# A change to a kernel

A Trainium2 kernel in raw Bass. Each change is traced through the code before it is run; then its result is given, and at the end why.

## The inputs

From the reference program:

~~~python
kernel_name = 'mk_prb_d1_jaxref_r4_0d889c'
_drawn_inputs = setup_inputs
def setup_inputs(seed: int=0):
    np.random.seed(seed)
    _w = jnp.asarray
    def _L0_attn_setup():
        import jax, jax.numpy as jnp
        import numpy as np
        B, S, E, H = (2, 512, 512, 16)
        NOPE, ROPE, VD = (128, 64, 128)
        QH = NOPE + ROPE
        LORA = 128
        ROPE_THETA = 10000.0
        EPS = 1e-06
        def _rope(xp, cos, sin):
            d2 = xp.shape[-1] // 2
            x1, x2 = (xp[..., :d2], xp[..., d2:])
            return jnp.concatenate([x1 * cos - x2 * sin, x2 * cos + x1 * sin], axis=-1)
        key = jax.random.key(seed)
        ks = jax.random.split(key, 5)
        sd = lambda n: 1.0 / np.sqrt(n)
        return {'x': jax.random.normal(ks[0], (B, S, E), jnp.float32), 'wq': jax.random.normal(ks[1], (E, H * QH), jnp.float32) * sd(E), 'wkv_a': jax.random.normal(ks[2], (E, LORA + ROPE), jnp.float32) * sd(E), 'wkv_b': jax.random.normal(ks[3], (LORA, H * (NOPE + VD)), jnp.float32) * sd(LORA), 'wo': jax.random.normal(ks[4], (H * VD, E), jnp.float32) * sd(H * VD), 'kv_norm_scale': jnp.ones((LORA,), jnp.float32)}
    _L0_attn_in = _L0_attn_setup()
    def _L0_ffn_setup():
        import math
        import jax, jax.numpy as jnp
        import numpy as np
        DIM = 512
        RANK = 8
        B, T = (4, 1024)
        def _orthogonal(key, n):
            a = jax.random.normal(key, (n, n), dtype=jnp.float32)
            q, r = jnp.linalg.qr(a)
            q = q * jnp.sign(jnp.diagonal(r))[None, :]
            return q
        key = jax.random.key(seed)
        kx, kf = jax.random.split(key)
        x = jax.random.normal(kx, (B, T, DIM), dtype=jnp.float32)
        fkeys = jax.random.split(kf, RANK)
        factors = jnp.stack([_orthogonal(fkeys[r], DIM) * (r + 1) ** (-0.5) for r in range(RANK)])
        bias = jnp.zeros((DIM,), dtype=jnp.float32)
        return {'x': x, 'factors': factors, 'bias': bias}
    _L0_ffn_in = _L0_ffn_setup()
    _d = {'L0_attn_x': _L0_attn_in['x'], 'L0_attn_wq': _L0_attn_in['wq'], 'L0_attn_wkv_a': _L0_attn_in['wkv_a'], 'L0_attn_wkv_b': _L0_attn_in['wkv_b'], 'L0_attn_wo': _L0_attn_in['wo'], 'L0_attn_kv_norm_scale': _L0_attn_in['kv_norm_scale'], 'L0_ffn_factors': _L0_ffn_in['factors'], 'L0_ffn_bias': _L0_ffn_in['bias']}
    _x0 = _d['L0_attn_x']
    _d['L0_attn_x'] = jax.random.normal(jax.random.fold_in(jax.random.key(seed), 1), (1, 2048, 512), dtype=_x0.dtype)
    del _x0
    return _d
def setup_inputs(seed=0):
    import zlib
    import numpy as np
    out = dict(_drawn_inputs(seed))
    spreads = {'L0_attn_kv_norm_scale': (1.0, 0.2), 'L0_ffn_bias': (0.0, 0.1)}
    factors = {}
    for name, (base, spread) in spreads.items():
        noise = np.random.default_rng([zlib.crc32(name.encode()), seed]).standard_normal(out[name].shape)
        drawn = base * np.exp(spread * noise) if base else spread * noise
        out[name] = jnp.asarray(drawn.astype(out[name].dtype))
    for name, factor in factors.items():
        out[name] = (out[name] * factor).astype(out[name].dtype)
    return out
~~~

## The kernel

This version passes the check below. Parts that the changes do not touch are left out, as marked.

~~~python
from contextlib import ExitStack
import numpy as np
import concourse.bass as bass
from concourse import mybir
F32, F32R = mybir.dt.float32, mybir.dt.float32r
F16, BF16 = mybir.dt.float16, mybir.dt.bfloat16
ALU = mybir.AluOpType
ACT = mybir.ActivationFunctionType
AX_X = mybir.AxisListType.X
P = 128
S, E, H = 2048, 512, 16
NOPE, ROPE, VD, LORA, RANK = 128, 64, 128, 128, 8
QH, HALF = NOPE + ROPE, ROPE // 2
CH = 512
NT, NC, KE, QT = S // P, S // CH, E // P, CH // P
NP = NT // 2
SCALE = QH ** -0.5
# ... lines 18 to 23 stand in the diff
I32 = mybir.dt.int32
NF = RANK * KE
ORDER = (3, 2, 1, 0)
NU = NC * H
FFN = tuple(range(NT // 2, NT)) + tuple(range(QT, 2 * QT)) + tuple(range(QT))
SBANKS, OB, MB = 4, 4, 5
MBANKS = 3
NEX, NST = 4, 8
def chunk(i):
    return ORDER[i // H]
def pieces(c, r):
    w = [CH] * c + [(r + 1) * P]
    if c and r == 0:
        w[c - 1:] = [CH - P, 2 * P]
    return [(sum(w[:p]), n) for p, n in enumerate(w)]
FIRST = [sum(QT * (chunk(m) + 1) for m in range(i)) for i in range(NU + 1)]
# ... lines 40 to 45 stand in the diff
def pe_at(e):
    return (e - 1, 0) if e % H == 0 else (e - 2, 3)
def value_tiles(i, r):
    if not 1 <= i <= NU:
# ... lines 50 to 54 left out
def fills(i, r):
    out = []
    if r == 0:
# ... lines 58 to 71 stand in the diff
            out.append(("sqf", 0))
        if i // H == NC - 1 and i + 1 < NU and (i + 1) % H:
            out.append(("parts", i + 1))
# ... lines 75 to 79 left out
    if r == 1:
        if i % 2 == 0 and i + 2 < H:
            out += [("nrm", i + 2), ("wpe", i + 2)]
        if i == 0:
# ... lines 84 to 90 stand in the diff
        if i % 2 and i + 3 < H:
            out.append(("sqp", i + 3))
    if r == 2 and i % 2 == 0 and i + 2 < H:
        out.append(("wpe_low", i + 2))
# ... lines 95 to 99 left out
    if r == 2:
        if 1 <= i <= H:
            out.append(("wvo", i - 1))
        if i + 2 < H:
            out.append(("wabs", i + 2))
        if i + 1 < NU and (i + 1) % H == 0:
            out.append(("parts", i + 1))
# ... lines 107 to 112 stand in the diff
            out.append(("sv", i + 3))
    if i == 0:
        out += [("bias", n) for n in range(2 * QT) if min((n + 1) // 3, 2) == r]
    for k in range(2, NC):
# ... lines 117 to 123 stand in the diff
        if t < NT:
# ... lines 125 to 136 stand in the diff
            pre.append(("pe", 0))
        if t == NT + 2:
            pre.append(("q", 0))
    body = [k for i in range(NU + 2) for r in range(QT) for k in fills(i, r) if k[0] in IN_BANKS]
    return pre, body
def build(nc, x, wq, wkv_a, wkv_b, wo, kvs, factors, bias, rope_t, rope_n, out):
    ctx = ExitStack()
    with ctx:
        def sb(name, shape, dt):
            return ctx.enter_context(nc.sbuf_tensor(name, shape, dt))
# ... lines 147 to 152 left out
        xT = sb("xT", [P, 2, KE, CH], F16)
        acc = sb("acc", [P, 2, QT, E], F32)
        st = sb("st", [P, NST, QT, 2, P], F16)
        ex = sb("ex", [P, NEX, CH], F32)
# ... lines 157 to 178 stand in the diff
        rot = sb("rot", [P, 2, CH], F32)
        junk = sb("junk", [P, CH], BF16)
# ... lines 181 to 184 left out
        tsum = sb("tsum", [P, 2, QT], F32)
        rden = sb("rden", [P, 2, QT], F32)
        ident = sb("ident", [P, P], F32)
        cmask = sb("cmask", [P, CH], BF16)
        eps = sb("eps", [P, 3], F32)
# ... lines 190 to 195 left out
        ps = ctx.enter_context(nc.psum_tensor("ps", [P, 8, CH], F32))
        q = sb("q", [P, 2, 3, CH], F16)
        with ExitStack() as stage_one:
            bias_sb = stage_one.enter_context(nc.sbuf_tensor("bias_all", [P, E], F32))
            ropen = stage_one.enter_context(nc.sbuf_tensor("ropen", [P, NT, 3, HALF], F32))
# ... lines 201 to 208 stand in the diff
            fsum, fland = [region[:, 1, n, :, :, :].rearrange("p a k n -> p (a k n)").bitcast(F32).rearrange(
                "p (k n) -> p k n", k=KE) for n in range(2)]
        pT = sb("pT", [P, 2, 2 * NT, CH], F16)
        acc_st = st[:, :, :, :, :].rearrange("p s t a n -> p (s t a n)").bitcast(F32).rearrange(
            "p (c t n) -> p c t n", c=2, t=QT)
        wa_f = vH[:, :, :].rearrange("p t n -> p (t n)").bitcast(F32)[:, 0:KE * QH].rearrange(
            "p (k n) -> p k n", k=KE)
# ... lines 216 to 236 stand in the diff
        names += [f"d_pT{n}" for n in range(NST)]
        z = {n: ctx.enter_context(nc.semaphore("s_" + n)) for n in names}
# ... lines 239 to 244 left out
        def f(ap):
            return ap.bitcast(F32)
        def bank(key):
            return ps[:, bank_of[use[key]], :]
        def by4(ap):
            return ap.rearrange("p (k n) -> p k n", k=KE)
# ... lines 251 to 271 left out
        def kv_cols(m):
            return slice(0 if m < H else P, 2 * P if m >= 3 else P)
        block = ctx.enter_context(nc.Block())
        @block.tensor
        def _(e):
            def three(o, a, b, first=True, last=True):
                e.matmul(o, a[0], b[0], start=first, stop=False)
                e.matmul(o, a[0], b[1], start=False, stop=False)
                return e.matmul(o, a[1], b[0], start=False, stop=last)
# ... lines 281 to 288 left out
            def wq_transpose(h):
                b = free_bank(("tq", h))
                e.wait_ge(z[f"d_wq{h % 2}"], 16 * (h // 2 + 1))
                for k4 in range(KE):
                    ins = e.transpose(b[:, k4 * P:(k4 + 1) * P], wsq[:, h % 2, k4, :], ident[:, :])
                ins.then_inc(z["p_tq"], 1)
            def kv_transpose(m):
                b = free_bank(("tkv", m))
                if m < H:
                    e.wait_ge(z["g_sk"], m // 2 + 1)
                    ins = e.transpose(b[:, 0:P], wsk[:, m % 2, :], ident[:, :])
                if m >= 3:
                    e.wait_ge(z["g_sv"], m - 2)
                    ins = e.transpose(b[:, P:2 * P], wsv[:, :], ident[:, :])
                ins.then_inc(z["p_tkv"], 1)
            def norm(key, ready, columns):
                b = free_bank(key)
                for name in ready:
                    e.wait_ge(z[name], count(key))
                e.matmul(b[:, 0:columns.shape[-1]], ones[:, :], columns, start=True, stop=True).then_inc(
                    z["p_" + key[0]], 1)
            def w_abs(h):
                b = free_bank(("wabs", h))
                e.wait_ge(z["v_tq"], h + 1)
                e.wait_ge(z["v_tkv"], h + 1)
                for k4 in range(KE):
                    cols = slice(k4 * P, (k4 + 1) * P)
                    ins = three(b[:, cols], [wX[:, a, cols] for a in range(2)], [wKV[:, a, 0:P] for a in range(2)])
# ... lines 317 to 323 stand in the diff
            def transpose_x(t):
                b = free_bank(("xt", t))
                e.wait_ge(z["a_xn"], t + 1)
                for k4 in range(KE):
                    ins = e.transpose(b[:, k4 * P:(k4 + 1) * P], xn[:, t % 2, k4 * P:(k4 + 1) * P], ident[:, :])
                ins.then_inc(z["p_xt"], 1)
            def latent_product(t):
# ... lines 331 to 336 left out
                for k4 in range(KE):
                    ins = three(latent_bank(t // 2)[:, t % 2, :], [x_tile(t, a)[:, k4, :] for a in range(2)],
# ... lines 339 to 403 left out
            def values(i, part):
# ... lines 405 to 408 left out
                elif part.start == 0:
                    last = [k for k, b in zip(pre_uses, bank_of) if b == OB][-1]
                    e.wait_ge(z["v_" + last[0]], count(last))
                    e.wait_ge(z["v_vL"], NP)
                for j in part:
# ... lines 414 to 418 left out
                    ins = three(ps[:, OB, n0:], [vH[:, j, :], vL[:, j, :]],
                                [pT[:, i % 2, 2 * j + a, n0:] for a in range(2)], j == 0, j == tiles - 1)
                if part.stop == tiles:
                    ins.then_inc(z["p_pv"], 1)
            def head_output(n):
                i, t = divmod(n, QT)
                b = free_bank(("out", n))
# ... lines 426 to 435 stand in the diff
                elif kind == "pe":
                    q_rope(n)
                elif kind == "pv":
# ... lines 439 to 447 left out
                elif kind == "wabs":
                    w_abs(n)
                elif kind == "ffn":
                    ffn(n)
                elif kind == "nrm":
# ... lines 453 to 458 stand in the diff
                if t < NT:
# ... lines 460 to 472 stand in the diff
                    q_rope(0)
# ... lines 474 to 485 left out
        def _(e):
            def normalize(t):
# ... lines 488 to 490 left out
                e.activation(xn[:, t % 2, :], x_in(t), ACT.Identity, bias=rstd[:, 2, t:t + 1],
                             scale=rstd[:, 1, t:t + 1]).then_inc(z["a_xn"], 1)
# ... lines 493 to 535 left out
            def squares(kind, i):
                w, at, total, load, loads = {
# ... lines 538 to 548 left out
            def factor_squares():
                e.wait_ge(z["g_fac"], NF - KE)
                for kind in ("sqp", "sq0", "sq1", "sqk"):
                    e.wait_ge(z["a_" + kind], 2)
                square_sum(fsum.rearrange("p k n -> p (k n)"), 0, nrf[:, :]).then_inc(z["a_sqf"], 1)
            def w_pe(i):
                e.wait_ge(z["v_tau"], i // 2 + 1)
                if i:
# ... lines 557 to 569 stand in the diff
            def rope_parts(i):
                e.wait_ge(z["g_rot"], i // 2 + 1)
                if i >= 2:
                    e.wait_ge(z["p_s"], FIRST[i - 1])
                e.activation(q[:, i % 2, 2, :], rot[:, 0, :], ACT.Copy).then_inc(z["a_parts"], 1)
            def exps(i, r, p):
# ... lines 576 to 583 left out
                e.activation(ex[:, n % NEX, 0:keys], s_bank(n)[:, 0:keys], ACT.Exp,
                             bias=nm[:, (i * QT + r) % 4:(i * QT + r) % 4 + 1], scale=scales[:, pair(i), 2:3],
                             accum_out=ssum[:, i % 2, r, p:p + 1]).then_inc(z["a_exp"], 1)
            def high_parts(i, r, p):
# ... lines 588 to 592 left out
                e.activation(stage(n, keys)[:, :, 0, :], ex[:, n % NEX, 0:keys].rearrange("p (t n) -> p t n", n=P),
                             ACT.Copy).then_inc(z["a_pH"], 1)
            def read_output(i):
# ... lines 596 to 602 stand in the diff
                elif kind == "parts":
                    rope_parts(n)
                elif kind == "pv":
# ... lines 606 to 609 left out
                elif kind == "wpe":
                    w_pe(n)
                elif kind == "nf":
# ... lines 613 to 618 stand in the diff
                e.wait_ge(z["v_fsc"], 1)
                e.activation(ff[:, 0, :, :], fsum, ACT.Identity, bias=eps[:, 2:3], scale=fsc[:, 1:2]).then_inc(
                    z["a_ff"], 1)
            e.wait_ge(z["g_zero"], 1)
            e.activation(ssq[:, 0, 0:1], eps[:, 0:1], ACT.Sqrt, bias=eps[:, 0:1])
            e.wait_ge(z["g_const"], 1)
# ... lines 625 to 665 left out
            for i in range(NU + 2):
                for r in range(QT):
                    last = chunk(i) if i < NU else -1
                    for p in range(last + 1):
                        exps(i, r, p)
                        if p:
# ... lines 672 to 683 stand in the diff
            def norm_stats(p2):
                e.wait_ge(z[f"d_x{p2 % 2}"], 16 * (p2 // 2 + 1))
                for t in range(2 * p2, 2 * p2 + 2):
                    ins = e.bn_stats(stats[:, t, :], x_in(t))
                ins.then_inc(z["v_bn"], 1)
                e.wait_ge(z["v_bn"], p2 + 1)
                for t in range(2 * p2, 2 * p2 + 2):
                    ins = e.bn_aggr(mv[:, t, :], stats[:, t, :])
# ... lines 692 to 699 left out
            def root(y, n):
                return e.tensor_scalar(y.bitcast(I32), n.bitcast(I32), -0.5, ROOT, ALU.mult, ALU.add)
            def fourth_root(y, n):
                return e.tensor_scalar(y.bitcast(I32), n.bitcast(I32), 0.25, FOURTH, ALU.mult, ALU.add)
            def row_powers(i):
# ... lines 705 to 710 left out
                e.tensor_tensor(nrm[:, 3:4], rows[:, 1:2], rows[:, 1:2], ALU.mult).then_inc(z["v_r8"], 1)
            def scale_pair(i):
                t, sc = tot[:, i // 2, :], scales[:, i // 2, :]
                b = bank(("nrm", i))
                e.wait_ge(z["p_nrm"], i // 2 + 1)
                e.tensor_reduce(t[:, 0:1], b[:, 0:3], AX_X, ALU.add)
                e.tensor_tensor(t[:, 1:2], b[:, 3:4], tiny[:, :], ALU.max).then_inc(z["v_nrm"], 1)
# ... lines 718 to 736 stand in the diff
                e.wait_ge(z["v_na"], 1)
                e.tensor_scalar(lat[:, 4:5], lat[:, 0:1], (KS / RS) ** 2, None, ALU.mult)
                root(lat[:, 3:4], lat[:, 0:1]).then_inc(z["v_aroot"], 1)
# ... lines 740 to 744 left out
            def scale_factors():
                e.wait_ge(z["p_nf"], 1)
                e.tensor_tensor(fsc[:, 1:2], bank(("nf", 0))[:, 0:1], tiny[:, :], ALU.max).then_inc(z["v_nf"], 1)
# ... lines 748 to 754 left out
                e.wait_ge(z["a_ff"], 1)
                e.scalar_tensor_tensor(out=ff[:, 1, :, :], in0=fsum, scalar=fsc[:, 1:2], in1=ff[:, 0, :, :],
                                       op0=ALU.mult, op1=ALU.subtract).then_inc(z["v_ff"], 1)
            def wq_transpose(h):
                b = bank(("tq", h))
# ... lines 760 to 800 stand in the diff
                    z["v_xt"], 1)
            def latent(p2):
# ... lines 803 to 814 left out
                for a in range(2):
                    ins = e.tensor_tensor(ktmp[:, :, a, :], halves[:, :, 1 - a, :], ropen[:, ts, 1 + a, :], ALU.mult)
                ins.then_inc(z["v_kva"], 1)
                e.wait_ge(z["v_kva"], p2 + 1)
                for d in (1, 0):
                    ins = e.tensor_tensor(turned[:, :, :, d, :], turned[:, :, :, 0, :], ktmp, ALU.add)
# ... lines 821 to 839 left out
                e.scalar_tensor_tensor(out=a, in0=bank(("ffn", n)), scalar=fsc[:, 2:3], in1=a, op0=ALU.mult,
                                       op1=ALU.add).then_inc(z["v_ffn"], 1)
# ... lines 842 to 854 left out
                e.tensor_tensor(rot[ROPE:P, 1, :], b[0:ROPE, :], tab[ROPE:P, 1, :], ALU.mult).then_inc(z["v_pe"], 1)
# ... lines 856 to 868 left out
            def row_max(i, r):
# ... lines 870 to 879 left out
                if i < H and r == 0:
                    e.wait_ge(z["v_scale"], i // 2 + 1)
                e.scalar_tensor_tensor(out=nm[:, R % 4:R % 4 + 1], in0=m, scalar=scales[:, pair(i), 3:4], in1=head[:, 0:1],
                                       op0=ALU.mult, op1=ALU.add).then_inc(z["v_nm"], 1)
            def denominators(i):
                c = chunk(i)
                s = ssum[:, i % 2, :, 0:c + 1]
# ... lines 887 to 896 stand in the diff
                a = acc[:, k % 2, t, :]
                if i % H == 0 and k >= 2:
                    e.wait_ge(z["g_bias"], k * QT + t + 1)
# ... lines 900 to 907 left out
            def fill(kind, n):
# ... lines 909 to 926 left out
                elif kind == "ffn":
                    ffn(n)
                elif kind == "r8":
# ... lines 930 to 935 stand in the diff
            norm_scale(0)
            norm_stats(1)
            norm_scale(1)
            for t in range(NT + 4):
# ... lines 940 to 946 left out
                if t == 1:
                    e.wait_ge(z["a_wa"], 1)
                    e.scalar_tensor_tensor(out=wa[:, 1, :, :], in0=wa_f, scalar=lat[:, 0:1], in1=wa[:, 0, :, :],
                                           op0=ALU.mult, op1=ALU.subtract).then_inc(z["v_wa"], 1)
                if t == 4:
# ... lines 952 to 964 stand in the diff
                    w_pe(0)
# ... lines 966 to 987 left out
        def _(e):
# ... lines 989 to 998 left out
                e.tensor_tensor(fsum[:, k4, :], fsum[:, k4, :], fland[:, n, :], ALU.add).then_inc(z["g_fac"], 1)
# ... lines 1000 to 1008 left out
                e.tensor_tensor(a, a, biasb if n < 2 * QT else wso[:, :], ALU.add).then_inc(z["g_bias"], 1)
            def scale_keys(i):
# ... lines 1011 to 1014 left out
                e.tensor_tensor(w, w, scl[:, 0:1].broadcast_to([P, 2 * P]), ALU.mult).then_inc(z["g_sk"], 1)
            def scale_values(m):
                e.wait_ge(z["v_scl"], 1)
# ... lines 1018 to 1027 stand in the diff
            def rope_parts(i):
                e.wait_ge(z["a_parts"], i + 1)
                if i == 0:
                    e.wait_ge(z["g_rot"], 1)
# ... lines 1032 to 1067 left out
            for i in range(NU + 1):
                for r in range(QT):
# ... lines 1070 to 1072 left out
                    for kind, n in fills(i, r):
                        if kind == "sk":
# ... lines 1075 to 1082 stand in the diff
                            rope_parts(n)
                        elif kind == "bias":
                            add_bias(n)
        @block.sync
        def _(e):
# ... lines 1088 to 1101 left out
            def load_wk(m):
                if m >= 2:
                    e.wait_ge(z["p_tkv"], m - 1)
                    e.wait_ge(z["a_sqk"], m // 2)
                e.dma_start(wsk[:, m % 2, :], wkv_b[:, m * 2 * P:m * 2 * P + P]).then_inc(z[f"d_wk{m % 2}"], 16)
            def load_wv(m):
                if m > 3:
                    e.wait_ge(z["p_tkv"], m)
# ... lines 1110 to 1116 stand in the diff
                    e.wait_ge(z["v_wpe"], i // 2)
                for half in range(2):
                    for b in range(2):
                        at, src = (2 * half + b) * HALF, (i + b) * QH + NOPE + half * HALF
                        e.dma_start(wsp[:, :, at:at + HALF], wqv[:, :, src:src + HALF]).then_inc(z["d_wp"], 16)
            def load_factor(i):
# ... lines 1123 to 1128 left out
                if i >= KE + 4:
                    e.wait_ge(z["g_fac"], i - KE - 3)
                e.dma_start(fland[:, n, :], src).then_inc(z[f"d_f{n}"], 16)
            def load_table(c):
                e.dma_start(tab[:, :, :], rope_t[:, :, c * CH:(c + 1) * CH]).then_inc(z["d_tab"], 16)
            def store_abs(h):
                e.wait_ge(z["v_wabs"], h + 1)
# ... lines 1136 to 1142 stand in the diff
            def load_abs(i):
                if i < H + 2:
                    e.wait_ge(z[f"d_sA{i % 2}"], 16 * (H // 2))
                e.wait_ge(z["p_q"], i - 1)
                e.dma_start(wA[:, i % 2, :, :], wA_d[i % H]).then_inc(z[f"d_lA{i % 2}"], 16)
            def load_vo(i):
# ... lines 1149 to 1155 stand in the diff
                e.wait_ge(z["p_pe"], i // 2)
                e.dma_start(wP[:, :, :], wP_d[i % H // 2]).then_inc(z["d_lP"], 16)
# ... lines 1158 to 1230 left out
            for i in range(NU + 2):
                k, h = divmod(i, H)
                for r in range(QT):
# ... lines 1234 to 1262 left out
                    if r == 1 and h == H - 3 and k + 1 < NC:
                        e.wait_ge(z["v_pe"], (k + 1) * H // 2)
                        load_table(ORDER[k + 1])
                    if r == 0 and h == H - 2 and k + 1 < NC:
                        load_chunk(k + 1)
# ... lines 1268 to 1274 stand in the diff
                    if h == 1 and k >= 1:
# ... lines 1276 to 1302 left out
    ins = [nc.dram_tensor(n + "_in", a.shape, F32, kind="ExternalInput").ap() for n, a in arrays.items()]
# ... lines 1304 to 1307 left out
~~~

## The check

Each version is built for the chip and then run in the instruction-level simulator with its race detector on. The run must end, and the outputs must be finite and agree with the reference within bounds. A version can fail by a data race, a semaphore race, a deadlock, NaN or inf, wrong values, a read of memory that it has not written, or a refusal by the build. The simulator fills memory that was never written with NaN and refuses most reads of bytes that still belong to an earlier tile. The race detector takes semaphore waits and drains, with what follows from them, as order. Queue order serves between TensorE's matmuls and transposes, except in the row-tile case below; on another engine it does not order a compute instruction's write after an earlier compute instruction's read, whatever the distance. It also counts as data races, when nothing orders them, two engines on one PSUM bank and 32-partition quadrant, reads included; two matmuls from different row tiles of one tiling mode into one bank and quadrant; and two Pool instructions in which different Q7 cores both read or both write the same 16 partitions, the cores being counted from each operand's start partition. A wait on an engine's compute instruction covers its earlier compute instructions. Most reads of SBUF or PSUM bytes last written under another tensor's name are refused, padding included.

## Change 1, to the kernel above

~~~diff
--- before.py
+++ after.py
@@ -18,6 +18,7 @@
 NEG = -1.0e30
 XS, VS, KS, WS, PS, BACK = 2.0 ** 10, 2.0 ** 12, 2.0 ** 8, 2.0 ** 15, 2.0 ** 15, 2.0 ** -14
 RS = XS * WS * BACK
+LOW = 2.0 ** 11
 HEADROOM = float(np.log(PS))
 TINY = 1.0e-30
 ROOT, FOURTH = float(0x5F3759DF), float(0x2FA00000)
@@ -40,6 +41,8 @@
 PIECES = FIRST[NU]
 def piece(i, r, p):
     return FIRST[i] + r * (chunk(i) + 1) + p
+def shrink(c):
+    return 2.0 ** -(24 + (0, 1, 2, 2)[c])
 def rows_done(R):
     i, r = divmod(R, QT)
     return piece(i, r, chunk(i)) + 1
@@ -58,14 +61,14 @@
         if i + 1 < NU:
             out.append(("q", i + 1))
         if 1 <= i <= H:
-            out += [("wo", i - 1), ("wo_low", i - 1)]
+            out.append(("sqv", i - 1))
     if i == NU - 1:
         out += [("out", (i - 2) * QT + t) for t in range(QT) if r == 3]
     elif 2 <= i:
         out.append(("out", (i - 2) * QT + r))
     if r == 0:
-        if i + 2 <= H + 2:
-            out.append(("tkv", i + 2))
+        if 1 <= i <= H:
+            out.append(("nv", i - 1))
         if i % 2 == 0 and i + 2 < H:
             out += [("sqk", i + 2), ("r8", i + 2)]
         if i == 0:
@@ -84,7 +87,11 @@
             out.append(("nf", 0))
         if i + 2 < H:
             out.append(("tq", i + 2))
-        if 1 <= i <= NU:
+        if i + 2 <= H + 2:
+            out.append(("tkv", i + 2))
+        if 1 <= i <= H:
+            out += [("wo", i - 1), ("wo_low", i - 1)]
+        if H <= i <= NU:
             out.append(("den", i - 1))
         if i // H < NC - 1 and i + 1 < NU and (i + 1) % H:
             out.append(("parts", i + 1))
@@ -107,6 +114,12 @@
         if i % 2 and i + 3 < H:
             out.append(("sq0", i + 3))
     if r == 3:
+        if 1 <= i < H:
+            out.append(("den", i - 1))
+        if 1 <= i <= H:
+            out.append(("ws", i - 1))
+        if i < H:
+            out.append(("sqo", i))
         if i % 2 and i + 3 < H:
             out += [("sk", i + 3), ("sq1", i + 3)]
         if 4 <= i + 3 <= H + 2:
@@ -117,7 +130,7 @@
         if i == k * H + 1:
             out.append(("bias", k * QT + r))
     return out
-IN_BANKS = ("q", "pe", "tkv", "wvo", "tq", "wabs", "out", "ffn", "nrm", "nf")
+IN_BANKS = ("q", "pe", "tkv", "wvo", "tq", "wabs", "out", "ffn", "nrm", "nf", "nv")
 def bank_order():
     pre = []
     for t in range(NT + 4):
@@ -125,12 +138,12 @@
             pre.append(("xt", t))
         if t == 0:
             pre.append(("na", 0))
-        if t in (5, 9):
-            pre += [("tq", t // 4 - 1), ("tkv", t // 4 - 1)]
         if t == 7:
             pre.append(("nrm", 0))
         if t in (8, 11):
-            pre.append(("wabs", t // 3 - 2))
+            pre += [("tq", t // 3 - 2), ("tkv", t // 3 - 2)]
+        if t in (10, 13):
+            pre.append(("wabs", t // 3 - 3))
         if t % 2 == 1 and 0 <= t // 2 - 2 < NP:
             pre.append(("kT", t // 2 - 2))
         if t == NT + 1:
@@ -157,22 +170,28 @@
         wA = sb("wA", [P, 2, 2, E], F16)
         wP = sb("wP", [P, 2, E], F16)
         wa = sb("wa", [P, 2, KE, QH], F16)
-        wX = sb("wX", [P, 2, E], F32R)
-        wKV = sb("wKV", [P, 2, 2 * P], F32R)
+        wX = sb("wX", [P, 2, E], F16)
+        wKV = sb("wKV", [P, 2, 2 * P], F16)
         wsq = sb("wsq", [P, 2, KE, P], F32)
         wso = sb("wso", [P, E], F32)
         wsp = sb("wsp", [P, KE, P], F32)
         wsk = sb("wsk", [P, 2, P], F32)
         wsv = sb("wsv", [P, P], F32)
         sqr = sb("sqr", [P, KE * CH], BF16)
+        sqs = sb("sqs", [P, E + P], BF16)
         nrm = sb("nrm", [P, 4], F32)
         rows = sb("rows", [P, 2], F32)
         nra = sb("nra", [P, 1], F32)
         nrf = sb("nrf", [P, 1], F32)
         lat = sb("lat", [P, 5], F32)
         fsc = sb("fsc", [P, 4], F32)
-        tot = sb("tot", [P, H // 2, 6], F32)
-        scales = sb("scales", [P, H // 2, 4], F32)
+        tot = sb("tot", [P, H // 2, 8], F32)
+        scales = sb("scales", [P, H // 2, 5], F32)
+        nv = sb("nv", [P, 2], F32)
+        vtot = sb("vtot", [P, H, 6], F32)
+        vsc = sb("vsc", [P, H, 3], F32)
+        rtmp = sb("rtmp", [P, 2, QT], F32)
+        oS = sb("oS", [P, CH], F32)
         ones = sb("ones", [P, P], F32)
         tiny = sb("tiny", [P, 1], F32)
         tab = sb("tab", [P, 2, CH], F32)
@@ -201,8 +220,9 @@
             kt_sb = stage_one.enter_context(nc.sbuf_tensor("kt", [P, 2, 2, 2 * P], F32))
             biasb = bias_sb[:, :]
             kt = [kt_sb[:, n, :, :] for n in range(2)]
-        wV = sb("wV", [P, 2, 2, E], F32R)
-        oT = sb("oT", [P, 2, CH], F32R)
+        wV = sb("wV", [P, 2, 3, E], F16)
+        oT = sb("oT", [P, 2, CH], F16)
+        gap = sb("gap", [P, 2 * E], F32)
         with nc.sbuf_tensor("early", [P, 2, 4, 2, KE, CH], F16) as region:
             early = [region[:, 0, 0, :, :, :], region[:, 0, 1, :, :, :], region[:, 1, 3, :, :, :]]
             ff = region[:, 1, 2, :, :, :]
@@ -216,21 +236,22 @@
         xn = rot
         ktmp = junk[:, 2 * P:4 * P].bitcast(F32).rearrange("p (t a n) -> p t a n", t=2, a=2)
         wA_d = nc.dram_tensor("w_abs", [H, P, 2, E], F16).ap()
-        wV_d = nc.dram_tensor("w_vo", [H, P, 2, E], F32).ap()
+        wV_d = nc.dram_tensor("w_vo", [H, P, 3, E], F16).ap()
         wP_d = nc.dram_tensor("w_pe", [H // 2, P, 2, E], F16).ap()
         xT_d = nc.dram_tensor("x_t", [NC - 1, P, 2 * KE, CH], F16).ap()
         ff_d = nc.dram_tensor("f_sum", [P, 2 * KE, CH], F16).ap()
         names = [
             "p_tq", "p_tkv", "p_wabs", "p_wvo", "p_xt", "p_kva", "p_kT", "p_ffn", "p_pe", "p_q", "p_out",
-            "p_s", "p_pv", "p_na", "p_nf", "p_nrm",
-            "a_sqa", "a_sqp", "a_sq0", "a_sq1", "a_sqk", "a_sqf", "a_wa", "a_sd", "a_xn", "a_xt", "a_sq", "a_rms", "a_kk", "a_vH", "a_kT", "a_ff", "a_wpe", "a_wo",
+            "p_s", "p_pv", "p_na", "p_nf", "p_nrm", "p_nv",
+            "a_sqv", "a_sqo", "a_ws", "a_oS", "a_sqa", "a_sqp", "a_sq0", "a_sq1", "a_sqk", "a_sqf", "a_wa", "a_sd", "a_xn", "a_xt", "a_sq", "a_rms", "a_kk", "a_vH", "a_kT", "a_ff", "a_wpe", "a_wo",
             "a_q", "a_parts", "a_o", "a_exp", "a_pH",
             "v_wa", "v_bn", "v_var", "v_rstd", "v_nmr", "v_xt", "v_rr", "v_kva", "v_kk", "v_vL",
             "v_kT", "v_ff", "v_scl", "v_na", "v_aroot", "v_froot", "v_lat", "v_nf", "v_fsc", "v_r4", "v_r8", "v_nrm",
+            "v_nv", "v_vroot", "v_vw", "v_vinv", "v_vsc", "v_w2", "v_rd",
             "v_fourth", "v_prod", "v_root", "v_inv", "v_tau", "v_scale", "v_tq_hi", "v_tq", "v_tkv_hi", "v_tkv", "v_wabs_hi", "v_wabs", "v_wvo_hi",
-            "v_wvo", "v_wpe", "v_q", "v_pe",
+            "v_wvo", "v_wpe", "v_wo", "v_q", "v_pe",
             "v_rm", "v_nm", "v_ffn", "v_ts", "v_den", "v_o", "v_out", "v_max",
-            "g_zero", "g_const", "g_sk", "g_sv", "g_wo", "g_fac", "g_bias", "g_rot", "g_parts", "g_pL",
+            "g_zero", "g_const", "g_sk", "g_sv", "g_fac", "g_bias", "g_rot", "g_parts", "g_pL",
             "d_wq0", "d_wq1", "d_wo", "d_wp", "d_wk0", "d_wk1", "d_wv", "d_scl", "d_tab", "d_x0", "d_x1", "d_w", "d_wa", "d_bias",
             "d_ropen", "d_f0", "d_f1", "d_f2", "d_f3", "d_xTs", "d_ffs", "d_ff", "d_bias2", "d_acc", "d_xT", "d_out",
             "d_sA0", "d_sA1", "d_sV0", "d_sV1", "d_sP", "d_lA0", "d_lA1", "d_lV0", "d_lV1", "d_lP"]
@@ -317,7 +338,7 @@
                 ins.then_inc(z["p_wabs"], 1)
             def w_vo(h):
                 b = free_bank(("wvo", h))
-                e.wait_ge(z["g_wo"], h + 1)
+                e.wait_ge(z["v_wo"], h + 1)
                 e.wait_ge(z["v_tkv"], h + 4)
                 three(b, [wKV[:, a, P:2 * P] for a in range(2)], [wV[:, h % 2, a, :] for a in range(2)]).then_inc(
                     z["p_wvo"], 1)
@@ -426,10 +447,13 @@
                 e.wait_ge(z["v_o"], i + 1)
                 if i < H:
                     e.wait_ge(z["v_wvo"], i + 1)
+                    e.wait_ge(z["a_ws"], i + 1)
                 else:
                     e.wait_ge(z[f"d_lV{i % 2}"], 16 * ((i - H) // 2 + 1))
-                three(b, [oT[:, a, t * P:(t + 1) * P] for a in range(2)],
-                      [wV[:, i % 2, a, :] for a in range(2)]).then_inc(z["p_out"], 1)
+                o = [oT[:, a, t * P:(t + 1) * P] for a in range(2)]
+                e.matmul(b, o[0], wV[:, i % 2, 0, :], start=True, stop=False)
+                e.matmul(b, o[0], wV[:, i % 2, 1, :], start=False, stop=False)
+                e.matmul(b, o[1], wV[:, i % 2, 2, :], start=False, stop=True).then_inc(z["p_out"], 1)
             def fill(kind, n):
                 if kind == "q":
                     q_latent(n)
@@ -453,6 +477,8 @@
                     norm((kind, n), ("a_sqp", "a_sq0", "a_sq1", "v_r8"), nrm[:, :])
                 elif kind == "nf":
                     norm((kind, n), ("a_sqf",), nrf[:, :])
+                elif kind == "nv":
+                    norm((kind, n), ("a_sqv", "a_sqo"), nv[:, :])
             e.wait_ge(z["g_const"], 1)
             for t in range(NT + 4):
                 p = t // 2
@@ -460,13 +486,13 @@
                     transpose_x(t)
                 if t == 0:
                     norm(("na", 0), ("a_sqa",), nra[:, :])
-                if t in (5, 9):
-                    wq_transpose(t // 4 - 1)
-                    kv_transpose(t // 4 - 1)
                 if t == 7:
                     norm(("nrm", 0), ("a_sqp", "a_sq0", "a_sq1", "v_r8"), nrm[:, :])
                 if t in (8, 11):
-                    w_abs(t // 3 - 2)
+                    wq_transpose(t // 3 - 2)
+                    kv_transpose(t // 3 - 2)
+                if t in (10, 13):
+                    w_abs(t // 3 - 3)
                 if t % 2 == 1 and 0 <= p - 2 < NP:
                     keys(p - 2)
                 if t == NT + 1:
@@ -557,13 +583,28 @@
                     e.wait_ge(z["p_pe"], i // 2)
                     e.wait_ge(z["d_sP"], 16 * (i // 2))
                 e.activation(by4(wP[:, 0, :]), wsp[:, :, :], ACT.Identity, bias=eps[:, 2:3],
-                             scale=scales[:, i // 2, 1:2]).then_inc(z["a_wpe"], 1)
+                             scale=scales[:, i // 2, 4:5]).then_inc(z["a_wpe"], 1)
             def w_o(h):
                 e.wait_ge(z["d_wo"], 16 * (h + 1))
                 if h >= 2:
                     e.wait_ge(z["p_out"], (h - 1) * QT)
                     e.wait_ge(z[f"d_sV{h % 2}"], 16 * (h // 2))
-                e.activation(wV[:, h % 2, 0, :], wso[:, :], ACT.Copy).then_inc(z["a_wo"], 1)
+                e.wait_ge(z["v_vw"], h + 1)
+                e.activation(wV[:, h % 2, 0, :], wso[:, :], ACT.Identity, bias=eps[:, 2:3],
+                             scale=vsc[:, h, 1:2]).then_inc(z["a_wo"], 1)
+            def value_squares(kind, h):
+                w, at, n, load, loads = {"sqo": (wso[:, :], 0, E, "d_wo", 16),
+                                         "sqv": (wsv[:, :], E, P, "g_sv", 1)}[kind]
+                e.wait_ge(z[load], loads * (h + 1))
+                if h:
+                    e.wait_ge(z["p_nv"], h)
+                    e.wait_ge(z["a_" + kind], h)
+                at0 = 0 if kind == "sqv" else 1
+                e.activation(sqs[:, at:at + n], w, ACT.Square, accum_out=nv[:, at0:at0 + 1]).then_inc(
+                    z["a_" + kind], 1)
+            def w_vo_small(h):
+                e.wait_ge(z["v_wvo_hi"], h + 1)
+                e.activation(wV[:, h % 2, 2, :], wV[:, h % 2, 0, :], ACT.Copy, scale=1.0 / LOW).then_inc(z["a_ws"], 1)
             def q_latent(i):
                 e.wait_ge(z["p_q"], i + 1)
                 e.activation(q[:, i % 2, 0, :], bank(("q", i)), ACT.Copy, scale=BACK).then_inc(z["a_q"], 1)
@@ -596,7 +637,10 @@
                 e.wait_ge(z["p_pv"], i + 1)
                 if i:
                     e.wait_ge(z["p_out"], i * QT)
-                e.activation(oT[:, 0, :], ps[:, OB, :], ACT.Copy).then_inc(z["a_o"], 1)
+                    e.wait_ge(z["v_o"], i)
+                e.activation(oT[:, 0, :], ps[:, OB, :], ACT.Copy, scale=shrink(chunk(i))).then_inc(z["a_o"], 1)
+                e.wait_ge(z["a_o"], i + 1)
+                e.activation(oS[:, :], oT[:, 0, :], ACT.Copy, scale=LOW).then_inc(z["a_oS"], 1)
             def fill(kind, n):
                 if kind == "q":
                     q_latent(n)
@@ -613,6 +657,10 @@
                     factors_high()
                 elif kind in ("sqp", "sq0", "sq1", "sqk"):
                     squares(kind, n)
+                elif kind in ("sqo", "sqv"):
+                    value_squares(kind, n)
+                elif kind == "ws":
+                    w_vo_small(n)
                 elif kind == "sqf":
                     factor_squares()
             def factors_high():
@@ -672,12 +720,12 @@
                             high_parts(i, r, p - 1)
                         if p == 2 and r < 2:
                             for kind, n in fills(i, r):
-                                if kind in ("q", "wo", "parts"):
+                                if kind in ("q", "wo", "parts", "sqv"):
                                     fill(kind, n)
                     if last >= 0:
                         high_parts(i, r, last)
                     for kind, n in fills(i, r):
-                        if last < 2 or r >= 2 or kind not in ("q", "wo", "parts"):
+                        if last < 2 or r >= 2 or kind not in ("q", "wo", "parts", "sqv"):
                             fill(kind, n)
         @block.vector
         def _(e):
@@ -718,19 +766,32 @@
                 e.wait_ge(z["v_nrm"], i // 2 + 1)
                 fourth_root(t[:, 2:3], t[:, 1:2]).then_inc(z["v_fourth"], 1)
                 e.wait_ge(z["v_fourth"], i // 2 + 1)
-                e.scalar_tensor_tensor(out=t[:, 3:4], in0=t[:, 2:3], scalar=lat[:, 4:5], in1=t[:, 0:1], op0=ALU.add,
-                                       op1=ALU.mult).then_inc(z["v_prod"], 1)
+                e.tensor_tensor(t[:, 1:2], t[:, 2:3], lat[:, 4:5], ALU.add).then_inc(z["v_prod"], 1)
                 e.wait_ge(z["v_prod"], i // 2 + 1)
-                root(t[:, 4:5], t[:, 3:4]).then_inc(z["v_root"], 1)
+                root(t[:, 3:5], t[:, 0:2]).then_inc(z["v_root"], 1)
                 e.wait_ge(z["v_root"], i // 2 + 1)
-                e.reciprocal(t[:, 5:6], t[:, 4:5]).then_inc(z["v_inv"], 1)
-                e.tensor_scalar(sc[:, 0:1], t[:, 4:5], WS, None, ALU.mult)
-                e.scalar_tensor_tensor(out=sc[:, 1:2], in0=t[:, 4:5], scalar=WS * KS / RS, in1=lat[:, 2:3],
+                e.tensor_tensor(t[:, 5:6], t[:, 3:4], t[:, 4:5], ALU.mult)
+                e.tensor_scalar(sc[:, 0:2], t[:, 3:5], WS, None, ALU.mult).then_inc(z["v_w2"], 1)
+                e.wait_ge(z["v_w2"], i // 2 + 1)
+                e.reciprocal(t[:, 6:7], t[:, 5:6]).then_inc(z["v_inv"], 1)
+                e.scalar_tensor_tensor(out=sc[:, 4:5], in0=t[:, 5:6], scalar=WS * KS / RS, in1=lat[:, 2:3],
                                        op0=ALU.mult, op1=ALU.mult).then_inc(z["v_tau"], 1)
                 e.wait_ge(z["v_inv"], i // 2 + 1)
                 c = SCALE / (WS * XS * BACK * KS)
-                e.tensor_scalar(sc[:, 2:3], t[:, 5:6], c, None, ALU.mult)
-                e.tensor_scalar(sc[:, 3:4], t[:, 5:6], -c, None, ALU.mult).then_inc(z["v_scale"], 1)
+                e.tensor_scalar(sc[:, 2:3], t[:, 6:7], c, None, ALU.mult)
+                e.tensor_scalar(sc[:, 3:4], t[:, 6:7], -c, None, ALU.mult).then_inc(z["v_scale"], 1)
+            def scale_value(h):
+                t, sc = vtot[:, h, :], vsc[:, h, :]
+                e.wait_ge(z["p_nv"], h + 1)
+                e.tensor_tensor(t[:, 0:2], bank(("nv", h))[:, 0:2], tiny[:, :].broadcast_to([P, 2]), ALU.max).then_inc(
+                    z["v_nv"], 1)
+                e.wait_ge(z["v_nv"], h + 1)
+                root(t[:, 2:4], t[:, 0:2]).then_inc(z["v_vroot"], 1)
+                e.wait_ge(z["v_vroot"], h + 1)
+                e.tensor_tensor(t[:, 4:5], t[:, 2:3], t[:, 3:4], ALU.mult)
+                e.tensor_scalar(sc[:, 0:2], t[:, 2:4], WS, None, ALU.mult).then_inc(z["v_vw"], 1)
+                e.wait_ge(z["v_vw"], h + 1)
+                e.reciprocal(sc[:, 2:3], t[:, 4:5]).then_inc(z["v_vsc"], 1)
             def scale_latent():
                 e.wait_ge(z["p_na"], 1)
                 e.tensor_tensor(lat[:, 0:1], bank(("na", 0))[:, 0:1], tiny[:, :], ALU.max).then_inc(z["v_na"], 1)
@@ -760,41 +821,58 @@
                 e.wait_ge(z["p_tq"], h + 1)
                 if h:
                     e.wait_ge(z["p_wabs"], h)
-                e.tensor_copy(wX[:, 0, :], b).then_inc(z["v_tq_hi"], 1)
+                e.wait_ge(z["v_w2"], h // 2 + 1)
+                size = scales[:, h // 2, 0:1]
+                e.tensor_scalar(wX[:, 0, :], b, size, None, ALU.mult).then_inc(z["v_tq_hi"], 1)
                 e.wait_ge(z["v_tq_hi"], h + 1)
-                e.tensor_tensor(wX[:, 1, :], b, f(wX[:, 0, :]), ALU.subtract).then_inc(z["v_tq"], 1)
+                e.scalar_tensor_tensor(out=wX[:, 1, :], in0=b, scalar=size, in1=wX[:, 0, :], op0=ALU.mult,
+                                       op1=ALU.subtract).then_inc(z["v_tq"], 1)
             def kv_transpose(m):
-                cols = kv_cols(m)
-                b = bank(("tkv", m))[:, cols]
+                b = bank(("tkv", m))
+                parts = []
+                if m < H:
+                    e.wait_ge(z["v_w2"], m // 2 + 1)
+                    parts.append((slice(0, P), scales[:, m // 2, 1:2]))
+                if m >= 3:
+                    e.wait_ge(z["v_vw"], m - 2)
+                    parts.append((slice(P, 2 * P), vsc[:, m - 3, 0:1]))
                 e.wait_ge(z["p_tkv"], m + 1)
                 if m:
                     e.wait_ge(z["p_wabs"], min(m, H))
                 if m > 3:
                     e.wait_ge(z["p_wvo"], m - 3)
-                e.tensor_copy(wKV[:, 0, cols], b).then_inc(z["v_tkv_hi"], 1)
+                for cols, size in parts:
+                    ins = e.tensor_scalar(wKV[:, 0, cols], b[:, cols], size, None, ALU.mult)
+                ins.then_inc(z["v_tkv_hi"], 1)
                 e.wait_ge(z["v_tkv_hi"], m + 1)
-                e.tensor_tensor(wKV[:, 1, cols], b, f(wKV[:, 0, cols]), ALU.subtract).then_inc(z["v_tkv"], 1)
+                for cols, size in parts:
+                    ins = e.scalar_tensor_tensor(out=wKV[:, 1, cols], in0=b[:, cols], scalar=size,
+                                                 in1=wKV[:, 0, cols], op0=ALU.mult, op1=ALU.subtract)
+                ins.then_inc(z["v_tkv"], 1)
             def w_abs(h):
                 b = bank(("wabs", h))
                 e.wait_ge(z["p_wabs"], h + 1)
                 if h >= 2:
                     e.wait_ge(z[f"d_sA{h % 2}"], 16 * (h // 2))
-                e.wait_ge(z["v_tau"], h // 2 + 1)
-                tau = scales[:, h // 2, 0:1]
-                e.tensor_scalar(wA[:, h % 2, 0, :], b, tau, None, ALU.mult).then_inc(z["v_wabs_hi"], 1)
+                e.tensor_scalar(wA[:, h % 2, 0, :], b, 1.0 / WS, None, ALU.mult).then_inc(z["v_wabs_hi"], 1)
                 e.wait_ge(z["v_wabs_hi"], h + 1)
-                e.scalar_tensor_tensor(out=wA[:, h % 2, 1, :], in0=b, scalar=tau, in1=wA[:, h % 2, 0, :],
+                e.scalar_tensor_tensor(out=wA[:, h % 2, 1, :], in0=b, scalar=1.0 / WS, in1=wA[:, h % 2, 0, :],
                                        op0=ALU.mult, op1=ALU.subtract).then_inc(z["v_wabs"], 1)
             def w_pe(i):
                 e.wait_ge(z["a_wpe"], i // 2 + 1)
-                e.scalar_tensor_tensor(out=by4(wP[:, 1, :]), in0=wsp[:, :, :], scalar=scales[:, i // 2, 1:2],
+                e.scalar_tensor_tensor(out=by4(wP[:, 1, :]), in0=wsp[:, :, :], scalar=scales[:, i // 2, 4:5],
                                        in1=by4(wP[:, 0, :]), op0=ALU.mult, op1=ALU.subtract).then_inc(z["v_wpe"], 1)
             def w_vo(h):
                 b = bank(("wvo", h))
                 e.wait_ge(z["p_wvo"], h + 1)
-                e.tensor_copy(wV[:, h % 2, 0, :], b).then_inc(z["v_wvo_hi"], 1)
+                e.tensor_scalar(wV[:, h % 2, 0, :], b, 1.0 / WS, None, ALU.mult).then_inc(z["v_wvo_hi"], 1)
                 e.wait_ge(z["v_wvo_hi"], h + 1)
-                e.tensor_tensor(wV[:, h % 2, 1, :], b, f(wV[:, h % 2, 0, :]), ALU.subtract).then_inc(z["v_wvo"], 1)
+                e.scalar_tensor_tensor(out=wV[:, h % 2, 1, :], in0=b, scalar=1.0 / WS, in1=wV[:, h % 2, 0, :],
+                                       op0=ALU.mult, op1=ALU.subtract).then_inc(z["v_wvo"], 1)
+            def w_o(h):
+                e.wait_ge(z["a_wo"], h + 1)
+                e.scalar_tensor_tensor(out=wV[:, h % 2, 1, :], in0=wso[:, :], scalar=vsc[:, h, 1:2],
+                                       in1=wV[:, h % 2, 0, :], op0=ALU.mult, op1=ALU.subtract).then_inc(z["v_wo"], 1)
             def transpose_x(t):
                 e.wait_ge(z["a_xt"], t + 1)
                 e.tensor_tensor(x_tile(t, 1), by4(bank(("xt", t))), x_tile(t, 0), ALU.subtract).then_inc(
@@ -887,10 +965,17 @@
                 e.wait_ge(z["a_exp"], FIRST[i + 1])
                 e.tensor_reduce(tsum[:, i % 2, :], s, AX_X, ALU.add).then_inc(z["v_ts"], 1)
                 e.wait_ge(z["v_ts"], i + 1)
-                e.reciprocal(rden[:, i % 2, :], tsum[:, i % 2, :]).then_inc(z["v_den"], 1)
+                e.reciprocal(rtmp[:, i % 2, :], tsum[:, i % 2, :]).then_inc(z["v_rd"], 1)
+                e.wait_ge(z["v_rd"], i + 1)
+                if i < H:
+                    e.wait_ge(z["v_vsc"], i + 1)
+                e.scalar_tensor_tensor(out=rden[:, i % 2, :], in0=rtmp[:, i % 2, :], scalar=1.0 / (WS * shrink(c)),
+                                       in1=vsc[:, i % H, 2:3].broadcast_to([P, QT]), op0=ALU.mult,
+                                       op1=ALU.mult).then_inc(z["v_den"], 1)
             def read_output(i):
-                e.wait_ge(z["a_o"], i + 1)
-                e.tensor_tensor(oT[:, 1, :], ps[:, OB, :], f(oT[:, 0, :]), ALU.subtract).then_inc(z["v_o"], 1)
+                e.wait_ge(z["a_oS"], i + 1)
+                e.scalar_tensor_tensor(out=oT[:, 1, :], in0=ps[:, OB, :], scalar=LOW * shrink(chunk(i)), in1=oS[:, :],
+                                       op0=ALU.mult, op1=ALU.subtract).then_inc(z["v_o"], 1)
             def head_output(n):
                 i, t = divmod(n, QT)
                 k = i // H
@@ -930,6 +1015,10 @@
                     row_powers(n)
                 elif kind == "nrm":
                     scale_pair(n)
+                elif kind == "nv":
+                    scale_value(n)
+                elif kind == "wo_low":
+                    w_o(n)
                 elif kind == "nf":
                     scale_factors()
             norm_stats(0)
@@ -952,13 +1041,13 @@
                     e.wait_ge(z["d_scl"], 16)
                     e.tensor_scalar(scl[:, 1:2], scl[:, 0:1], 1.0 / VS, None, ALU.mult).then_inc(z["v_scl"], 1)
                     row_powers(0)
-                if t in (5, 9):
-                    wq_transpose(t // 4 - 1)
-                    kv_transpose(t // 4 - 1)
                 if t == 7:
                     scale_pair(0)
                 if t in (8, 11):
-                    w_abs(t // 3 - 2)
+                    wq_transpose(t // 3 - 2)
+                    kv_transpose(t // 3 - 2)
+                if t in (10, 13):
+                    w_abs(t // 3 - 3)
                 if t % 2 == 0 and 0 <= p - 2 < NP:
                     value_parts(p - 2)
                 if t == 13:
@@ -1018,10 +1107,6 @@
                 e.wait_ge(z["d_wv"], 16 * (m - 2))
                 e.tensor_tensor(wsv[:, :], wsv[:, :], scl[:, 1:2].broadcast_to([P, P]), ALU.mult).then_inc(
                     z["g_sv"], 1)
-            def w_o(h):
-                e.wait_ge(z["a_wo"], h + 1)
-                e.tensor_tensor(wV[:, h % 2, 1, :], wso[:, :], f(wV[:, h % 2, 0, :]), ALU.subtract).then_inc(
-                    z["g_wo"], 1)
             def q_rope(i):
                 e.wait_ge(z["v_pe"], i // 2 + 1)
                 e.tensor_tensor(rot[:, 0, :], rot[:, 0, :], rot[:, 1, :], ALU.add).then_inc(z["g_rot"], 1)
@@ -1075,8 +1160,6 @@
                             scale_keys(n)
                         elif kind == "sv":
                             scale_values(n)
-                        elif kind == "wo_low":
-                            w_o(n)
                         elif kind == "pe":
                             q_rope(n)
                         elif kind == "parts":
@@ -1110,7 +1193,7 @@
                 e.dma_start(wsv[:, :], wkv_b[:, (m - 3) * 2 * P + P:(m - 2) * 2 * P]).then_inc(z["d_wv"], 16)
             def load_wo(h):
                 if h:
-                    e.wait_ge(z["g_wo"], h)
+                    e.wait_ge(z["v_wo"], h)
                 e.dma_start(wso[:, :], wo[h * VD:(h + 1) * VD, :]).then_inc(z["d_wo"], 16)
             def load_wp(i):
                 if i:
@@ -1136,7 +1219,8 @@
                 e.dma_start(wA_d[h], wA[:, h % 2, :, :]).then_inc(z[f"d_sA{h % 2}"], 16)
             def store_vo(h):
                 e.wait_ge(z["v_wvo"], h + 1)
-                e.dma_start(wV_d[h], f(wV[:, h % 2, :, :])).then_inc(z[f"d_sV{h % 2}"], 16)
+                e.wait_ge(z["a_ws"], h + 1)
+                e.dma_start(wV_d[h], wV[:, h % 2, :, :]).then_inc(z[f"d_sV{h % 2}"], 16)
             def store_pe(i):
                 e.wait_ge(z["v_wpe"], i // 2 + 1)
                 e.dma_start(wP_d[i // 2], wP[:, :, :]).then_inc(z["d_sP"], 16)
@@ -1149,7 +1233,7 @@
                 if i < H + 2:
                     e.wait_ge(z[f"d_sV{i % 2}"], 16 * (H // 2))
                 e.wait_ge(z["p_out"], (i - 1) * QT)
-                e.dma_start(f(wV[:, i % 2, :, :]), wV_d[i % H]).then_inc(z[f"d_lV{i % 2}"], 16)
+                e.dma_start(wV[:, i % 2, :, :], wV_d[i % H]).then_inc(z[f"d_lV{i % 2}"], 16)
             def load_pe(i):
                 if i == H:
                     e.wait_ge(z["d_sP"], 16 * (H // 2))
@@ -1268,7 +1352,7 @@
                     if r == 3 and h == 4 and 2 <= k + 1 < NC:
                         load_residual(k + 1)
                     if r == 0 and i == H + 1:
-                        e.wait_ge(z["g_wo"], H)
+                        e.wait_ge(z["v_wo"], H)
                         load_bias(wso[:, :], "d_bias2")
                     if r == 3 and i == 2 * H + 1:
                         load_factors()
~~~

### Trace

1. Hunks in order.
- `LOW` = 2048 and `shrink(c)` = 2^-24, -25, -26, -26 are added.
- `fills`: `sqv` and `nv` at r0, `tkv`, `wo`, `wo_low` at r1, `den` at r3 for i<16, `ws` and `sqo` at r3. `nv` joins `IN_BANKS`.
- Prologue: `tq`/`tkv` move to t=8, 11 and `wabs` to t=10, 13.
- Buffers: `wX`, `wKV`, `wV` (three planes) and `oT` become F16; `sqs`, `nv`, `vtot`, `vsc`, `rtmp`, `oS`, `gap` are new. `wV_d` follows.
- Semaphores `p_nv`, `a_sqv`, `a_sqo`, `a_ws`, `a_oS`, `v_nv`, `v_vroot`, `v_vw`, `v_vinv`, `v_vsc`, `v_w2`, `v_rd`, `v_wo` come; `g_wo` goes.
- Tensor: `w_vo`, `head_output`, `nv`. Scalar: `w_o`, `value_squares`, `w_vo_small`, `read_output`. Vector: `scale_pair`, `scale_value`, both transposes, `w_abs`, `w_vo`, `w_o`, `denominators`, `read_output`. Pool loses `w_o`. Sync: `load_wo`, `store_vo`, `load_vo`, the bias wait.

2. Does the overlay still fit? `bias_all` is 2048 B, `ropen` 16·3·32·4 = 6144, `kt` 4096: 12288. After them `wV` is 2·3·512·2 = 6144, `oT` 2048, `gap` 4096: 12288, so `early` keeps its start. Elsewhere the growth is 1280+64+32+8+384+192+32+2048 = 4040 less 3072 for `wX` and `wKV`: about 1 KB. The total cannot be formed.

3. Who still reads the bytes under `wV`? Slot 0 plane 0 lies on `bias_all`, as the first plane did before, but is now written later: `w_o(0)` moved from (1,r0) to (1,r1) and gained `v_vw`. Plane 1 follows `a_wo`. Plane 2 and slot 1 lie on `ropen`, whose printed reader is Vector's prologue; they follow `v_wvo_hi` or `v_vw`. `oT` follows `p_pv`. The Pool bias reads were already ordered before plane 0's write by something the prints do not fully show, and Scalar's earlier waits all remain.

4. Value chain for h=0. `sqo(0)` runs at (0,r3) on `d_wo` 16. `sqv(0)` at (1,r0) waits `g_sv` 1. `nv(0)` waits both counts through `count`, whose lines are left out. Vector reads the bank and raises `v_nv`, which is the name that `free_bank` uses. `root(t[:, 2:4]...)` and `v_vw` follow, each waited. `w_o(0)` at (1,r1) waits `v_vw` 1; `w_o` low raises `v_wo`; `w_vo(0)` at (1,r2) waits `v_wo` 1 and `v_tkv` 4. `tkv(3)` is at (1,r1), after `nv(0)`, and waits `v_vw` 1. The order holds.

5. Can `load_wv` overwrite `wsv` under `sqv`? It waits only `p_tkv` m. Load m=4 waits `p_tkv` 4, that is `tkv(3)`; TensorE issued `nv(0)` before it, behind `a_sqv` 1. Last, m=18: `p_tkv` 18 is `tkv(17)` at i=15, behind `nv(14)`, which waits `a_sqv` 15. The chain closes every trip.

6. `wso`: `load_wo(h)` waits `v_wo` h; that Vector step waited `a_wo` h, and `sqo(h-1)` is earlier on Scalar. A wait on an engine's compute instruction covers its earlier compute instructions. The bias load waits `v_wo` 16.

7. `nv` and `sqs` reuse: `sqo(1)` at (1,r3) waits `p_nv` 1, raised by `nv(0)` at (1,r0); `sqv(1)` likewise at (2,r0). Own-engine rewrites of `sqs` wait `a_sqo` or `a_sqv`.

8. `wV` slot reuse. `w_vo` overwrites plane 0 behind `p_wvo`, after TensorE waited `v_wo`, so Vector's own read is done. `ws` reads plane 0 behind `v_wvo_hi`. `w_o(2)` waits `p_out` 4, and `head_output` waited `a_ws` 1. `store_vo` waits both writers, so all three planes are written. `load_vo(16)` waits `p_out` 60, covering head 14.

9. `wX` and `wKV`: `wX` is rewritten behind `p_wabs` h, whose matmul waited `v_tq` h. `wKV` for m=17 has `p_wabs` 16 and `p_wvo` 14; `wvo(13)` waited `v_tkv` 17, so Vector's earlier read is closed. In the low-part instructions only `b` is in PSUM, within VectorE's limit of one PSUM tensor input (the Trainium skill, PSUM page).

10. `scale_pair`: `t[:, 1:2]` is rewritten behind `v_fourth`. `t[:, 5:6]` is written before the instruction that raises `v_w2`. `tq(0)` at t=8 follows `scale_pair(0)` at t=7; `tq(2)` at (0,r1) follows `nrm(2)` in the list. Dropping `v_tau` from `w_abs` leaves `p_wabs` h+1 and `d_sA`.

11. `read_output`: Scalar reads OB, waits `a_o`, writes `oS`, and Vector reads OB behind `a_oS`, so the two never share the bank. `oS` and `oT[:, 0]` are rewritten behind `v_o` i, `oT[:, 1]` behind `p_out` through `a_oS`.

12. `den`: for i=1..15 at r3, for 16..65 at r1, so `den(15)` is at (16,r1): no gap and no repeat. `out(h)` starts at i=h+2, after `den(h)` at (h+1,r3). `vsc[:, i % H, 2:3]` is ready by `v_vsc`. The rewrite of `rden` sits behind `v_rd`, which covers Vector's earlier `head_output` reads.

13. Scales. The wvo product is WS²·rv·ro, divided by WS; `oT` carries `shrink`; `rden` divides by WS·shrink and by rv·ro. They cancel, VS included, and `o[1]`·plane 2 has LOW/LOW. Range: 2048·2^15·2^12·11 ≈ 2^41.5, times 2^-26, is about 46000, under 65504; one key gives 2^27·2^-24 = 8. Weights: an element is at most its norm, so at most about 1.04·32768. Typical `wsv` is 2e-5·362·32768 ≈ 240. Two fp16 parts hold about 22 bits. `wabs`/WS equals the old tau product.

14. Deadlock? TensorE's `nv` at (i,r0) waits Scalar at (i,0,p=2), which needs scores and `nm` of row (i,0). Vector's `wo_low` at (i,r1) waits Scalar at (i,1,p=2). Scalar never needs Vector's later rows there. The 8 staging slots cover two rows of four pieces. `store_vo` now waits `a_ws` at the end of (h+1,r3), and `load_wo(h)` a Vector step at (h,r1); their sync positions are left out, as is the sync prologue against `tq` at t=8. That risk stays open.

15. Bank order: prologue `nrm`, `tq`, `tkv`, `wabs`, `kT` is the same on TensorE and in `bank_order`. t//3-2 gives 0, 1 and t//3-3 gives 0, 1. The body uses `fills` on both sides.

16. Weighing: no printed line yields a fault. The riskiest new access is Scalar's `sqv` read of `wsv` against the next `load_wv`, closed by `e.wait_ge(z["p_tkv"], m)` behind `nv` on TensorE. What remains is a hang from the unseen sync positions. A pass is expected.

Verdict before the run: it passes the check (chance of passing: 77 in 100).

### Result

The version passed the check. It also gave the right result on a Trainium2 chip.

## Why change 1 passed

A near version failed with a data race:

~~~text
RaceCondition: Single-core race (core 0)
READ(early) without proper synchronization with prior op WRITE(kt) which is DVE instruction #61, but this READ is only synchronized with DVE instructions through #33. The current op is SDMA packets on HWDGE queue of SP (qSPDynamicHW) engines 0,1,2,3,4,5,6,7,8,9,10,11,12,13,14,15 (#35 on engine 0).
Prior Instruction I-15918 : DVE TensorTensor out=[dt.float32@kt_set+640:[[1024, 128], [256, 2], [64, 2], [1, 32]]] in=[dt.float32@kt_set+640:[[1024, 128], [256, 2], [64, 2], [1, 32]], dt.float32@junk_set+128:[[256, 128], [1, 128]]] op=AluOpType.add  update:S[s_v_kk]++1
[cut]
~~~

From that version to this one:

~~~diff
--- before.py
+++ after.py
@@ -223,5 +223,5 @@
         wV = sb("wV", [P, 2, 3, E], F16)
         oT = sb("oT", [P, 2, CH], F16)
-        gap = sb("gap", [P, E], F32)
+        gap = sb("gap", [P, 2 * E], F32)
         with nc.sbuf_tensor("early", [P, 2, 4, 2, KE, CH], F16) as region:
             early = [region[:, 0, 0, :, :, :], region[:, 0, 1, :, :, :], region[:, 1, 3, :, :, :]]
~~~

The place most easily broken is the scratch overlay. `bias_all`, `ropen` and `kt` take 2048 + 6144 + 4096 = 12288 B. The later tensors reuse that space, and `early` begins after them.

In the parent, `wV` and `oT` in F32R took 8192 + 4096 = 12288 B, so `early` began where `kt` ended. In F16, with three planes, they take 6144 + 2048 = 8192 B. `gap = sb("gap", [P, 2 * E], F32)` supplies the missing 4096 B.

The near version's `[P, E]` gap supplies 2048 B. `early` then starts 2048 B into `kt`, on its second half. The message's DVE add writes `kt` from element 640, byte 2560, inside that overlap. An SP DMA then reads `early`, ordered only through DVE instruction #33 while the write is #61. That DMA is likely a store of the early x tiles; its issuing line is not printed.

The two versions differ in that line alone, so the full gap removes the race. The stack placement of the buffers follows from the code and fits the message. The deciding rule comes from the message: a compute instruction's write and a DMA's read of the same bytes under two tensor names need order between them, from waits or drains and what follows from them. The full version passed the check and gave the right result on the chip.

The trace in hindsight. The forecast was right, and step 2 decided it: 6144 + 2048 + 4096 keeps `early` at 12288. It did not say that `gap` covers `kt`, and step 16 ranked `wsv` as riskier.

Step 12 is false in "at r1 for 16..65": the line is `H <= i <= NU` with NU = 64, so 16..64, giving `den(15)` to `den(63)`. Step 13's "equals the old tau product" is false: a product of two approximate `root` values differs slightly from `root` of the product. The reciprocal of `t[:, 5:6]` compensates.

Steps 3, 4 and 14 rest partly on left-out lines: the Pool bias ordering, `count`, and the sync positions. The pass settles the hang doubt of step 14 and the space doubt of step 2.

To carry over. When a dtype or plane change resizes buffers laid over released scratch, add up both sides in bytes and check that the next tensor still starts past every scratch buffer whose accesses are not ordered with its own.
